# A change to a kernel

A Trainium2 kernel in raw Bass. Each change is traced through the code before it is run; then its result is given, and at the end why.

## The inputs

From the reference program:

~~~python
kernel_name = 'mk_gps_d1_gnn_r8_853ba5'
~~~

The reference program's inputs, by name, type and shape:

~~~text
x: float32 [12500, 256]
src: int32 [200000]
dst: int32 [200000]
L0_gnn_w1: float32 [256, 256]
L0_gnn_b1: float32 [256]
L0_gnn_gamma: float32 [256]
L0_gnn_beta: float32 [256]
L0_gnn_w2: float32 [256, 256]
L0_gnn_b2: float32 [256]
L0_gnn_w_gcn: float32 [256, 256]
L0_gnn_b_gcn: float32 [256]
L0_mix_wq: float32 [256, 256]
L0_mix_bq: float32 [256]
L0_mix_wk: float32 [256, 256]
L0_mix_bk: float32 [256]
L0_mix_wv: float32 [256, 256]
L0_mix_bv: float32 [256]
L0_mix_wo: float32 [256, 256]
L0_mix_bo: float32 [256]
L0_ffn_W_gat: float32 [256, 16]
L0_ffn_att_src: float32 [4, 4]
L0_ffn_att_dst: float32 [4, 4]
L0_ffn_b_gat: float32 [16]
L0_ffn_ln_gamma: float32 [16]
L0_ffn_ln_beta: float32 [16]
L0_ffn_W1: float32 [4, 256, 512]
L0_ffn_b1: float32 [4, 512]
L0_ffn_W2: float32 [4, 512, 256]
L0_ffn_b2: float32 [4, 256]
L0_ffn_edge_index: int32 [2, 131072]
~~~

## The kernel

This version passes the check below. Parts that the changes do not touch are left out, as marked.

~~~python
from contextlib import ExitStack, nullcontext
import concourse.bass as bass
from concourse import mybir
F32 = mybir.dt.float32
I32 = mybir.dt.int32
U32 = mybir.dt.uint32
U16 = mybir.dt.uint16
BF16 = mybir.dt.bfloat16
ALU = mybir.AluOpType
ACT = mybir.ActivationFunctionType
AX = mybir.AxisListType
N = 12500
D = 256
P = 128
TN = 125
NT = N // TN
SUB = 4
BN = SUB * TN
NB = N // BN
# ... lines 20 to 26 left out
HALVES = 2
ROUND = BATCH * HALVES
def steps_for(edges, unit):
    most = (edges + NT * P * unit) // P
    return -(-most // ROUND) * ROUND
UNIT_GCN = 1
S_GCN = steps_for(E_GCN, UNIT_GCN)
G_GCN = -(-S_GCN // P)
NE, FF = 4, 512
MC = FF // P
GH = 4
BIG = 1e30
# ... lines 39 to 44 stand in the diff
LIST = P * GC
LOW, TOP = 10, 17
EARLY = 21
HEAD = 2
def blocks(eng, body):
    with eng.Fori(0, NB // 2) as i:
        body(i * 2, i, 0)
        body(i * 2 + 1, i, 1)
    if NB % 2:
        body(NB - 1, NB // 2, 0)
class Mem:
    def __init__(self, nc, ctx):
        self.nc, self.ctx, self.sems, self.kept = nc, ctx, [], []
        ctx.callback(self.clear)
    def clear(self):
        if not self.sems + self.kept:
            return
        with self.nc.Block() as block:
            @block.gpsimd
            def _(pool):
                for s in self.sems + self.kept:
# ... lines 66 to 68 left out
    def sb(self, name, shape, dt=F32):
        return self.ctx.enter_context(self.nc.sbuf_tensor(name, shape, dt))
    def ps(self, name, shape, dt=F32):
        return self.ctx.enter_context(self.nc.psum_tensor(name, shape, dt))
    def sem(self, name):
        self.sems.append(self.nc.alloc_semaphore(name))
        return self.sems[-1]
    def gather_sem(self, name):
        self.kept.append(self.nc.alloc_semaphore(name))
        return self.kept[-1]
    def dram(self, name, shape, dt=F32):
        return self.nc.dram_tensor(name, shape, dt).ap()
def constants(nc, m, K):
    K.ident = m.sb("ident", [P, P])
    K.ones = m.sb("ones", [P, P])
    K.before = m.sb("before", [P, P])
    K.iota = m.sb("iota", [P, P])
    K.iota_h = m.sb("iota_h", [P, P], BF16)
    K.head = m.sb("head", [P, P])
    K.part = m.sb("part", [P, 1])
# ... lines 89 to 120 left out
def rows_in_two(sp, out, src, sem):
    for p0, p1 in ((0, 120), (120, TN)):
        sp.dma_start(out[p0:p1], src[p0:p1]).then_inc(sem, 16)
def places(nc, K, tag, n_part, cols, tile_h, cnt_all, base, place, unsorted=None):
    with ExitStack() as ctx:
# ... lines 126 to 135 left out
        counted, summed, chain, placed, marked, ranked, kept = (m.sem(tag + x) for x in (
            "_counted", "_summed", "_chain", "_placed", "_marked", "_ranked", "_kept"))
        q = slice(0, n_part)
        with nc.Block() as block:
            @block.vector
            def _(dve):
                with where(dve, unsorted):
# ... lines 143 to 164 left out
                    def keep(t, e, r):
                        dve.wait_ge(ranked, t + 1)
                        dve.wait_ge(kept, t + 1)
                        dve.sem_inc(passed, 1)
                        dve.copy_predicated(place_f[q], eq[q, e], run[q, r]).then_inc(kept, 1)
                    dve.sem_inc(kept, 1)
# ... lines 171 to 173 left out
                    with dve.Fori(0, (NT - 4) // 6) as i:
                        for j in range(6):
                            t = i * 6 + j
                            dve.wait_ge(kept, t + 1)
                            mark(t + 2, (j + 2) % 3)
                            sum_up(t + 1, (j + 1) % 3, (j + 1) % 2)
                            keep(t, j % 3, j % 2)
                    for t in range((NT - 4) // 6 * 6, NT):
                        dve.wait_ge(kept, t + 1)
# ... lines 183 to 186 left out
                        keep(t, t % 3, t % 2)
                    dve.wait_ge(kept, NT + 1)
# ... lines 189 to 199 left out
class Scatter:
# ... lines 201 to 206 left out
    def run(self, pool, first, rounds):
        q = self.q
        def one(i, h):
            c = (i + first) * (BATCH * HALVES) + h * BATCH
# ... lines 211 to 235 left out
    K.unsorted = m.sb("unsorted", [1, 1], I32)
    K.gcn_pay = m.sb("gcn_pay", [P, GCN_C, 2], I32)
    K.gcn_tile = m.sb("gcn_tile", [P, GCN_C], BF16)
    K.gcn_node = m.sb("gcn_node", [P, GCN_C], BF16)
# ... lines 240 to 245 left out
        after = m.sb("after", [P, 1], I32)
# ... lines 247 to 301 left out
def first_half(nc, K, A):
# ... lines 303 to 306 left out
    with ExitStack() as ctx:
# ... lines 308 to 311 left out
        b1c = m.sb("b1c", [P, KC])
        b2c = m.sb("b2c", [P, KC])
        b2r = m.sb("b2r", [P, KC, P])
        on = K.so_x[:, 0, 0:TN * HB].bitcast(BF16).rearrange("p (s n b) -> p s n b", s=2, b=HB)
        ot = K.so_x[:, 1, 0:NT * HB].bitcast(BF16).rearrange("p (s b n) -> p s b n", s=2, b=HB)
        number = K.so_own[:, 0:TN * HB // 2].bitcast(BF16).rearrange("p (n b) -> p n b", b=HB)
        xin = m.sb("a_xin", [P, 3, SUB, D])
        xn = m.sb("a_xn", [P, 2, SUB, D])
        xnT = m.sb("a_xnT", [P, 2, KC, BN])
        st6 = m.sb("a_st6", [P, 2, SUB, 6])
        mv = m.sb("a_mv", [P, 2, SUB, 2])
        rs = m.sb("a_rs", [P, 2, SUB, 2])
        stats = m.sb("a_stats", [P, KC, NB, 6])
        by_tile = m.sb("a_by_tile", [P, TN])
        deg = m.sb("a_deg", [P, NT])
        pdeg = m.ps("a_pdeg", [P, 2, P])
        ptr = m.ps("a_ptr", [P, KC, 512])
        ph = m.ps("a_ph", [P, KC, 512])
        pw = m.ps("a_pw", [P, 512])
        pb = m.ps("a_pb", [P, 512])
        (w_s, both_s, numbered, node_s, tile_s, used, st_s, mv_s, eps_s, root_s, rec_s, xn_s, turned, xnT_s, h_s, hT_s,
         stat_s, deg_s, v) = (m.sem("a_" + s) for s in (
             "w", "both", "numbered", "node", "tile", "used", "st", "mv", "eps", "root", "rec", "xn", "turned", "xnT",
             "h", "hT", "stat", "deg", "v"))
        x_in = [m.sem(f"a_x_in{s}") for s in range(3)]
        stored = [m.sem(f"a_stored{s}") for s in range(2)]
        q = slice(0, TN)
        def hT(k):
            return K.acc[:].rearrange("p (k j) f -> p k (j f)", j=SUB)[:, k, 0:KC * BN].rearrange("p (c n) -> p c n", c=KC)
        with nc.Block() as block:
            @block.sync
            def _(sp):
                def load(k):
                    if k >= 3:
                        sp.wait_ge(xn_s, (k - 2) * SUB)
                    rows_in_two(sp, xin[:, k % 3], A.x[k * BN:(k + 1) * BN].rearrange("(j p) f -> p j f", p=TN), x_in[k % 3])
                load(0)
                for t, a in ((w1T, A.w1T), (w2, A.w2), (wgT, A.wgT)):
                    sp.dma_start(t[:], a.rearrange("(c p) o -> p c o", p=P)).then_inc(w_s, 16)
                with nc.allow_non_contiguous_dma(reason="biases"):
                    for t, a in ((b1c, A.b1), (b2c, A.b2)):
                        sp.dma_start(t[:], a.rearrange("(c p) -> p c", p=P)).then_inc(w_s, 16)
                load(1)
                load(2)
                for k in range(NB):
                    if k + 3 < NB:
                        load(k + 3)
                    sp.wait_ge(xnT_s, (k + 1) * KC)
                    sp.dma_start(K.xnT_d[k], xnT[:, k % 2]).then_inc(stored[k % 2], 16)
                for s in range(2):
                    sp.wait_ge(stored[s], 16 * ((NB + 1 - s) // 2))
            @block.tensor
            def _(pe):
                def degrees(r):
                    pe.wait_ge(node_s, r + 1)
                    pe.wait_ge(tile_s, r + 1)
                    for b in range(HB):
                        mm = pe.matmul(pdeg[0:NT, 0, q], ot[0:c, r % 2, b], on[0:c, r % 2, :, b], start=r == 0 and b == 0,
                                       stop=r == rounds - 1 and b == HB - 1)
                    mm.then_inc(used, 1)
                def turn(k):
                    pe.wait_ge(xn_s, (k + 1) * SUB)
                    if k:
                        pe.wait_ge(xnT_s, k * KC)
                    for ch in range(KC):
                        for j in range(SUB):
# ... lines 378 to 407 left out
                pe.wait_ge(deg_s, 1)
                pe.transpose(pdeg[q, 1, 0:NT], by_tile[0:NT], K.ident[0:NT, 0:NT]).then_inc(both_s, 1)
                pe.wait_ge(deg_s, 3)
                pe.matmul(pb[:, D:D + NT], K.ones[q], K.degree[q], start=True, stop=True).then_inc(both_s, 1)
            @block.scalar
            def _(act):
# ... lines 414 to 418 left out
                for k in range(NB):
# ... lines 420 to 427 left out
                    for o in range(KC):
                        act.wait_ge(h_s, k * KC + o + 1)
                        act.activation(hT(k)[:, o], ph[:, o, 0:BN], ACT.Identity, bias=b1c[:, o:o + 1]).then_inc(hT_s, 1)
                act.wait_ge(deg_s, 2)
                act.activation(deg[q], deg[q], ACT.Sqrt).then_inc(root_s, 1)
            @block.vector
            def _(dve):
                def onehot(r):
# ... lines 436 to 438 left out
                    dve.tensor_tensor(on[0:c, r % 2], number[0:c], K.gcn_node[0:c, cols].unsqueeze(1).to_broadcast([c, TN, HB]),
                                      ALU.is_equal).then_inc(node_s, 1)
                    wide = [c, HB, NT]
                    dve.tensor_tensor(ot[0:c, r % 2], K.iota_h[0:c, 0:NT].unsqueeze(1).to_broadcast(wide),
                                      K.gcn_tile[0:c, cols].unsqueeze(2).to_broadcast(wide), ALU.is_equal).then_inc(tile_s, 1)
# ... lines 444 to 453 left out
                def normalise(k):
                    s = k % 2
                    dve.wait_ge(root_s, k + 1)
                    dve.reciprocal(rs[q, s, :, 0], rs[q, s, :, 1]).then_inc(rec_s, 1)
                    dve.wait_ge(rec_s, k + 1)
                    if k >= 2:
                        dve.wait_ge(turned, (k - 1) * KC)
                    for j in range(SUB):
                        dve.tensor_scalar(xn[q, s, j], xin[q, k % 3, j], mv[q, s, j, 0:1], rs[q, s, j, 0:1],
                                          ALU.subtract, ALU.mult).then_inc(xn_s, 1)
                def of_h(k):
                    for o in range(KC):
                        dve.wait_ge(hT_s, k * KC + o + 1)
                        dve.bn_stats(stats[:, o, k], hT(k)[:, o]).then_inc(stat_s, 1)
                dve.tensor_copy(number, K.iota_h[:, 0:TN].unsqueeze(2).to_broadcast([P, TN, HB])).then_inc(numbered, 1)
                dve.wait_ge(numbered, 1)
                onehot(0)
                statistics(0)
                normalise(0)
                for k in range(NB):
                    if k:
                        onehot(k * each)
                    if k + 1 < NB:
                        statistics(k + 1)
                    onehot(k * each + 1)
                    if k + 1 < NB:
                        normalise(k + 1)
                    onehot(k * each + 2)
# ... lines 482 to 488 left out
                dve.tensor_copy(by_tile[0:NT], pdeg[0:NT, 0, q]).then_inc(deg_s, 1)
                of_h(NB - 1)
                dve.wait_ge(both_s, 3)
                dve.tensor_scalar(deg[q], pdeg[q, 1, 0:NT], 1.0, None, ALU.add).then_inc(deg_s, 1)
                dve.tensor_copy(K.degree[q], pdeg[q, 1, 0:NT]).then_inc(deg_s, 1)
                dve.wait_ge(stat_s, NB * KC)
# ... lines 495 to 499 left out
                dve.reciprocal(K.dinv[q], deg[q]).then_inc(v, 1)
# ... lines 501 to 504 left out
def table_rows(nc, K, A):
    with ExitStack() as ctx:
# ... lines 507 to 517 left out
        G = G_GCN
# ... lines 519 to 529 left out
        first = m.sb("t_first", [P, G])
# ... lines 531 to 539 left out
        def hT(k):
            return K.acc[:].rearrange("p (k j) f -> p k (j f)", j=SUB)[:, k, 0:KC * BN].rearrange("p (c n) -> p c n", c=KC)
        with nc.Block() as block:
            @block.sync
            def _(sp):
# ... lines 545 to 547 left out
                for k in range(NB):
# ... lines 549 to 556 left out
                    rows_in_two(sp, K.table[k * BN:(k + 1) * BN].rearrange("(j p) f -> p j f", p=TN),
# ... lines 558 to 568 left out
            def _(pe):
# ... lines 570 to 586 left out
                for k in range(NB):
                    product(k)
                    if k in at:
                        turn(at.index(k))
            @block.scalar
            def _(act):
# ... lines 593 to 595 left out
                def relu(k):
                    if k >= 2:
                        act.wait_ge(px_s, (k - 1) * 2)
                    for c in range(KC):
                        act.activation(r[:, k % 2, c], hT(k)[:, c], ACT.Relu, bias=shift[:, c:c + 1],
                                       scale=scale[:, c:c + 1]).then_inc(relu_s, 1)
                def rows(k):
# ... lines 603 to 607 left out
                for k in range(NB):
                    if k + 1 < NB:
                        relu(k + 1)
                    rows(k)
            @block.vector
            def _(dve):
# ... lines 614 to 640 left out
                st = step[:].unsqueeze(2).to_broadcast(both)
                done(dve.tensor_tensor(ended[:], ch_end[:].unsqueeze(1).to_broadcast(both), st, ALU.is_le))
                done(dve.tensor_tensor(mine[:], ch_start[:].unsqueeze(1).to_broadcast(both), st, ALU.is_le))
                done(dve.tensor_tensor(mine[:], mine[:], ended[:], ALU.subtract))
                done(dve.tensor_tensor(mine[:], mine[:], over[:].unsqueeze(1).to_broadcast(both), ALU.mult))
                done(dve.tensor_reduce(first[:], mine[:], AX.X, ALU.add))
                done(dve.scalar_tensor_tensor(first[:], step[:], float(P), first[:], ALU.mult, ALU.add))
# ... lines 648 to 650 left out
                ins = dve.tensor_scalar(first_i[:], first[:], float(E_GCN), None, ALU.min)
# ... lines 652 to 662 left out
                def take(g):
                    dve.wait_ge(turned, g + 1)
                    dve.tensor_copy(K.gcn_srcT[:, g * P:(g + 1) * P], ptr[:, g % 2, 0]).then_inc(used, 1)
                    dve.tensor_copy(K.gcn_dstT[:, g * P:(g + 1) * P], ptr[:, g % 2, 1]).then_inc(used, 1)
                for k in range(NB):
                    for a in range(2):
# ... lines 669 to 672 left out
                        dve.tensor_tensor(tmp[q, k % 2, two], px[q, k % 2, two],
                                          K.b_both[q].unsqueeze(1).to_broadcast([TN, 2, D]), ALU.add).then_inc(tmp_s, 1)
                    if k + 1 in at:
                        split_up(at.index(k + 1))
                    if k - 1 in at:
                        take(at.index(k - 1))
# ... lines 679 to 683 left out
def gather_mix(nc, K, A):
    RING, HB = 4, 16
    with ExitStack() as ctx:
        m = Mem(nc, ctx)
        rows = m.sb("g_rows", [P, RING, 4, D])
# ... lines 689 to 747 left out
        first = m.sb("so_first", [P, 4])
# ... lines 749 to 761 left out
        K.goes, K.opens, K.cut = (flat[:, 4 * HALF - (i + 1) * GC:4 * HALF - i * GC] for i in range(3))
        K.gat_src = own[:, 0:GC].bitcast(U32)
        with nc.Block() as block:
            @block.gpsimd
            def _(pool):
                pool.iota(loops, [[-1, HALF]], base=E_GAT - 1, channel_multiplier=-HALF).then_inc(made, 1)
                pool.iota(odd[:], [[1, 1]], base=0, channel_multiplier=1).then_inc(made, 1)
                for g in range(S_GCN // 4):
                    if g >= RING:
                        pool.wait_ge(mm_s, 2 * (g - RING + 1))
                    for j in range(4):
                        pool.indirect_dma_start(out=rows[:, g % RING, j], out_offset=None, in_=K.table,
# ... lines 774 to 777 left out
            def _(sp):
# ... lines 779 to 782 left out
                sp.dma_start(bv, A.bv.rearrange("(a c o) -> a c o", a=1, c=KC).to_broadcast([P, KC, P])).then_inc(w_s, 16)
# ... lines 784 to 788 left out
                def load(k):
                    if k >= 2:
                        sp.wait_ge(kv_s, (k - 1) * SUB)
                    sp.dma_start(xnT[:, k % 2], K.xnT_d[k]).then_inc(in_n[k % 2], 16)
                def load2(k):
# ... lines 794 to 798 left out
                    rows_in_two(sp, xo[:, k % 2], A.x[k * BN:(k + 1) * BN].rearrange("(j p) f -> p j f", p=TN), in_x[k % 2])
                load(0)
                load(1)
                for k in range(NB):
                    sp.wait_ge(qf_s, (k + 1) * KC)
                    sp.dma_start(K.qT_d[k], qf[:, k % 2]).then_inc(out_q[k % 2], 16)
                    if k + 2 < NB:
                        load(k + 2)
# ... lines 807 to 811 left out
                for k in range(NB):
# ... lines 813 to 820 left out
                    rows_in_two(sp, K.pre_d[k], xo[:, k % 2], out_x[k % 2])
# ... lines 822 to 827 left out
            def _(pe):
                def gathered(p):
                    g, j = divmod(p, 2)
# ... lines 831 to 835 left out
                    for b in range(2):
                        mm = pe.matmul(ps[q, p % 4, b], hot[:, g % 4, 2 * j + b], rows[:, g % RING, 2 * j + b],
# ... lines 838 to 912 left out
                def degrees(i):
                    r, b0 = divmod(4 * i, HB)
# ... lines 915 to 965 left out
                for p in range(SLOTS):
                    gathered(p)
                    k, r = divmod(p - MIX1, W1)
# ... lines 969 to 976 left out
                    k, r = divmod(p - MIX2, W2)
# ... lines 978 to 989 left out
            def _(act):
# ... lines 991 to 1065 left out
                for p in range(SLOTS):
                    k, r = divmod(p - MIX1, W1)
# ... lines 1068 to 1072 left out
                    k, r = divmod(p - MIX2, W2)
# ... lines 1074 to 1078 left out
            def _(dve):
                def build(g):
# ... lines 1081 to 1083 left out
                    dve.tensor_tensor(hot[:, g % 4], K.iota[:, q].unsqueeze(1).to_broadcast(shape),
                                      K.gcn_dstT[:, 4 * g:4 * g + 4].unsqueeze(2).to_broadcast(shape), ALU.is_equal
# ... lines 1086 to 1106 left out
                def middle(i):
# ... lines 1108 to 1114 left out
                    if i == 2:
# ... lines 1116 to 1121 left out
                        dve.tensor_tensor(zc[:], mask[:], kvs[:, :, P:P + 1].to_broadcast([P, KC, 8]), ALU.mult).then_inc(mid_s, 1)
# ... lines 1123 to 1152 left out
                def degrees(i):
                    r, at = divmod(i, W3)
# ... lines 1155 to 1159 left out
                    if at == 0:
                        dve.tensor_tensor(on[:, r % 2], number, node_h[:, cols].unsqueeze(1).to_broadcast([P, TN, HB]),
                                          ALU.is_equal).then_inc(node_s, 1)
                    else:
                        wide = [P, HB, NT]
                        dve.tensor_tensor(ot[:, r % 2], K.iota_h[:, 0:NT].unsqueeze(1).to_broadcast(wide),
                                          tile_h[:, cols].unsqueeze(2).to_broadcast(wide), ALU.is_equal).then_inc(tile_s, 1)
                def numbers(i):
# ... lines 1168 to 1174 left out
                    if i == 2:
                        dve.tensor_copy(number[:], K.iota_h[:, q].unsqueeze(2).to_broadcast([P, TN, HB])).then_inc(id_s, 1)
                        dve.wait_ge(id_s, 4)
                def sorter():
# ... lines 1179 to 1196 left out
                    step(dve.tensor_scalar(o16[:, :, 0], loops, float(N - 1), None, ALU.min), wait=False)
# ... lines 1198 to 1260 left out
                def lists():
# ... lines 1262 to 1279 left out
                    then(dve.tensor_reduce(first[:, 0:1], col, AX.X, ALU.min))
                    yield
                    then(dve.tensor_scalar(K.whole[:], first[:, 0:1], float(GC), -BIG, ALU.is_lt, ALU.mult))
                    then(dve.tensor_scalar(first[:, 0:1], first[:, 0:1], float(GC), None, ALU.min))
                    then(dve.scalar_tensor_tensor(first[:, 1:2], K.part[:], float(GC), first[:, 0:1], ALU.mult, ALU.add))
                    then(dve.tensor_scalar(first[:, 2:3], K.part[:], float(1 - GC), float(LIST + 1), ALU.mult, ALU.add))
                    then(dve.tensor_scalar(first[:, 3:4], first[:, 0:1], 0.5, None, ALU.is_lt))
                    then(dve.tensor_tensor(first[:, 2:3], first[:, 2:3], first[:, 3:4], ALU.mult))
                    then(dve.scalar_tensor_tensor(K.gat_head[:, 1:2], first[:, 1:2], -1.0, first[:, 2:3], ALU.add, ALU.add))
# ... lines 1289 to 1300 left out
                for p in range(SLOTS):
# ... lines 1302 to 1306 left out
                    k, r = divmod(p - MIX1, W1)
# ... lines 1308 to 1313 left out
                    k, r = divmod(p - MIX2, W2)
# ... lines 1315 to 1342 left out
def second_norm(nc, K, A):
    with ExitStack() as ctx:
# ... lines 1345 to 1356 left out
        trow = m.sb("c_trow", [P, NT, TROW])
        ptr = m.ps("c_ptr", [P, 2, KC, 512])
        ph = m.ps("c_ph", [P, 2, 512])
        S = {n: m.sem("c_" + n) for n in (
            "w", "x1", "st", "mv", "eps", "root", "rec", "xf", "turned", "xfT", "h", "h_sb", "prod", "row", "trow", "out", "pass")}
# ... lines 1362 to 1364 left out
        with nc.Block() as block:
            @block.sync
            def _(sp):
                sp.dma_start(wg[:], A.W_gat.rearrange("(c p) o -> p c o", p=P)).then_inc(S["w"], 16)
                for n, a in enumerate((A.att_src, A.att_dst)):
                    sp.dma_start(att[:, n], a.rearrange("(o h) e -> o (h e)", o=1).to_broadcast([P, GW])
                                 ).then_inc(S["w"], 16)
                def load(k, i, s):
                    sp.wait_ge(S["x1"], k * SUB + SUB)
                    for p0, p1 in ((0, 120), (120, TN)):
                        sp.dma_start(pre[p0:p1, s], K.pre_d[bass.ds(k, 1)].rearrange("a p j f -> p (a j) f")[p0:p1]
                                     ).then_inc(l_in[s], 16)
# ... lines 1377 to 1383 left out
                                 ).then_inc(xf_s[s], 16)
                load(0, 0, 0)
                load(1, 0, 1)
                with sp.Fori(0, (NB - 3) // 2) as i:
                    for s in range(2):
                        load(i * 2 + 2 + s, i + 1, s)
                        store(i * 2 + s, i, s)
                load(NB - 1, 0, 0)
                store(NB - 3, 0, 0)
                store(NB - 2, 0, 1)
                store(NB - 1, 0, 0)
                for s in range(2):
# ... lines 1396 to 1402 stand in the diff
                dve.sem_inc(S["x1"], 2 * SUB)
                dve.wait_ge(S["w"], 16 * 3)
                def statistics(k, i, s):
                    dve.wait_ge(l_in[s], i * 32 + 32)
                    dve.wait_ge(x1_s[s], i * 32)
                    for j in range(SUB):
                        t = k * SUB + j
                        dve.scalar_tensor_tensor(x1[0:TN, s, j], K.acc[0:TN, bass.ds(t, 1), :].rearrange("p a f -> p (a f)"),
                                                 K.dinv[0:TN, bass.ds(t, 1)], pre[0:TN, s, j], ALU.mult, ALU.add
                                                 ).then_inc(S["x1"], 1)
                    dve.wait_ge(S["x1"], k * SUB + 3 * SUB)
                    for j in range(SUB):
# ... lines 1415 to 1441 left out
                dve.tensor_copy(trow[0:TN, :, 0:GW], hg[0:TN]).then_inc(S["row"], 1)
                for a, out in ((0, trow[0:TN, :, GW:ROW]), (1, trow[0:TN, :, ROW:TROW])):
                    dve.tensor_tensor(prod[0:TN], hg[0:TN], att[0:TN, a].unsqueeze(1).to_broadcast(shape), ALU.mult
# ... lines 1445 to 1448 left out
                dve.sem_inc(S["trow"], 1)
# ... lines 1450 to 1485 left out
class Expert:
# ... lines 1487 to 1490 left out
        self.b2 = m.sb("f_b2", [P, NE, D])
        self.xfT = m.sb("f_xfT", [P, 2, KC, BN])
        self.hh = m.sb("f_hh", [P, 2, MC, BN])
    def up(self, pe, ph, s, e, o):
        for c in range(KC):
            mm = pe.matmul(ph[:, o, 0:BN], self.w1[:, e, c, o * P:(o + 1) * P], self.xfT[:, s, c],
                           start=c == 0, stop=c == KC - 1)
        return mm
    def down(self, pe, py, e, j):
        for c in range(MC):
            mm = pe.matmul(py[0:TN, e % 2, j // 2, (j % 2) * D:(j % 2 + 1) * D], self.hh[:, e % 2, c, j * TN:(j + 1) * TN],
# ... lines 1502 to 1515 stand in the diff
        e_ = m.sb("n_e", [P, GH, W])
        mx = m.sb("n_mx", [P, 2, GH, W + 1])
        wf = m.sb("n_wf", [P, 2, GH, W])
        x = m.sb("n_x", [P, GW, W])
        o_ = m.sb("n_o", [P, 2, W, TROW])
        x1 = m.sb("p_x1", [P, 2, SUB, D])
        xb = m.sb("p_xb", [P, SUB, D])
        ob = m.sb("p_ob", [P, 2, SUB, NE, D])
        ph = m.ps("p_ph", [P, MC, 512])
        py = m.ps("p_py", [P, 2, 2, 512])
        head_s, v, exp_s, max_s, eaten, zeroed = (m.sem("n_" + s) for s in ("head", "v", "exp", "max", "eaten", "zeroed"))
        w_s, up_s, hh_s, down_s, xb_s, ob_s = (m.sem("p_" + s) for s in ("w", "up", "hh", "down", "xb", "ob"))
# ... lines 1528 to 1531 left out
        kept = [m.sem(f"p_kept{s}") for s in range(2)]
        TO_EXP, ALL = 15, 36
        OBS = NE * 2
        with nc.Block() as block:
            @block.gpsimd
            def _(pool):
                pool.indirect_dma_start(out=first[:], out_offset=None, in_=K.gtab,
                                        in_offset=bass.IndirectOffsetOnAxis(ap=K.gat_head[:, 0:1], axis=0)
                                        ).then_inc(head_s, 16)
                for c in range(chunks):
                    if c >= 3:
                        pool.wait_ge(eaten, c - 2)
                    for j in range(W):
                        pool.indirect_dma_start(out=rows[:, c % 3, j], out_offset=None, in_=K.gtab,
                                                in_offset=bass.IndirectOffsetOnAxis(
                                                    ap=K.gat_src[:, c * W + j:c * W + j + 1], axis=0)
                                                ).then_inc(got[c % 3], 16)
            @block.sync
            def _(sp):
                def load(k):
                    s = k % 2
                    if k >= 2:
                        sp.wait_ge(up_s, (k - 1) * NE * MC)
                    sp.dma_start(X.xfT[:, s], K.xfT_d[k].rearrange("p c n -> p c n")).then_inc(in_x[s], 16)
                    if k >= 2:
                        sp.wait_ge(xb_s, (k - 1) * NE)
                    rows_in_two(sp, x1[:, s], K.x1_d[k], in_1[s])
                def keep(c):
                    sp.wait_ge(v, (c + 1) * ALL)
                    sp.wait_ge(max_s, c + 1)
                    sp.dma_start(K.gout[0:LIST].rearrange("(p c) f -> p c f", p=P)[:, c * W:(c + 1) * W], o_[:, c % 2]
                                 ).then_inc(stored[c % 2], 16)
                for e in range(NE):
                    sp.dma_start(X.w1[:, e], A.W1[e].rearrange("(c p) o -> p c o", p=P)).then_inc(w_s, 16)
                    sp.dma_start(X.w2[:, e], A.W2[e].rearrange("(c p) o -> p c o", p=P)).then_inc(w_s, 16)
                    sp.dma_start(X.b2[:, e], A.b2f[e:e + 1].to_broadcast([P, D])).then_inc(w_s, 16)
                    with nc.allow_non_contiguous_dma(reason="biases"):
                        sp.dma_start(X.b1[:, e], A.b1f[e].rearrange("(c p) -> p c", p=P)).then_inc(w_s, 16)
                load(0)
# ... lines 1571 to 1584 stand in the diff
                    sp.wait_ge(kept[s], 32 * ((EARLY + 1 - s) // 2))
                sp.wait_ge(zeroed, 17)
            @block.tensor
            def _(pe):
                pe.wait_ge(w_s, 64 * NE)
                def up(k, e):
                    for o in range(MC):
                        n = k * (NE * MC) + e * MC + o
                        if n >= MC:
                            pe.wait_ge(hh_s, n - MC + 1)
                        X.up(pe, ph, k % 2, e, o).then_inc(up_s, 1)
                def down(k, e):
                    pe.wait_ge(hh_s, k * (NE * MC) + (e + 1) * MC)
                    if k or e >= 2:
                        pe.wait_ge(ob_s, k * OBS + (e - 1) * 2)
                    for j in range(SUB):
                        X.down(pe, py, e, j).then_inc(down_s, 1)
                for k in range(EARLY):
# ... lines 1603 to 1609 left out
            def _(dve):
# ... lines 1611 to 1616 left out
                def to_exponents(c):
                    s, q, span = c % 3, c % 2, slice(c * W, (c + 1) * W)
                    by_col = rows[:, s].rearrange("p w f -> p f w")
                    opens, cut = (t[:, span].unsqueeze(1).to_broadcast([P, GH, W]) for t in (K.opens, K.cut))
                    if c == 0:
                        step(dve.memset(mx[:, q, :, 0:1], -BIG))
                        dve.wait_ge(head_s, 16)
                    else:
                        step(dve.tensor_copy(mx[:, q, :, 0:1], mx[:, 1 - q, :, W:W + 1]))
                    dve.wait_ge(got[s], 16 * W * (c // 3 + 1))
                    step(dve.tensor_tensor(am[:], by_col[:, ROW:TROW], opens, ALU.mult))
                    for h in range(GH):
                        last = first[:, ROW + h:ROW + h + 1] if c == 0 else ad[:, 1 - q, h, W - 1:W]
                        step(dve.tensor_tensor_scan(ad[:, q, h], K.goes[:, span], am[:, h], last, ALU.mult, ALU.add),
                             wait=h == GH - 1)
                    step(dve.tensor_tensor(e_[:], ad[:, q], by_col[:, GW:ROW], ALU.add))
                    step(dve.scalar_tensor_tensor(e_[:], e_[:], 0.2, e_[:], ALU.mult, ALU.max))
                    dve.wait_ge(max_s, max(c - 1, 0))
                    for h in range(GH):
                        step(dve.tensor_tensor_scan(mx[:, q, h, 1:W + 1], K.cut[:, span], e_[:, h], mx[:, q, h, 0:1],
                                                    ALU.add, ALU.max), wait=h == GH - 1)
                    step(dve.tensor_tensor(wf[:, 0], e_[:], mx[:, q, :, 1:W + 1], ALU.subtract), wait=False)
                    step(dve.tensor_tensor(wf[:, 1], mx[:, q, :, 0:W], cut, ALU.add))
                    step(dve.tensor_tensor(wf[:, 1], wf[:, 1], mx[:, q, :, 1:W + 1], ALU.subtract), wait=False)
                    assert n[0] == c * ALL + TO_EXP
                def sums(c):
                    s, q = c % 3, c % 2
                    by_col = rows[:, s].rearrange("p w f -> p f w")
                    dve.wait_ge(exp_s, c + 1)
                    heads = [P, GH, NE, W]
                    step(dve.tensor_tensor(x[:].rearrange("p (h e) w -> p h e w", h=GH),
                                           by_col[:, 0:GW].rearrange("p (h e) w -> p h e w", h=GH),
                                           wf[:, 0].unsqueeze(2).to_broadcast(heads), ALU.mult))
                    dve.sem_inc(eaten, 1)
                    if c >= 2:
                        dve.wait_ge(stored[q], 16 * (c // 2))
                    for g in range(ROW):
                        h = g // NE if g < GW else g - GW
                        step(dve.tensor_tensor_scan(o_[:, q, :, g], wf[:, 1, h], x[:, g] if g < GW else wf[:, 0, h],
                                                    0.0 if c == 0 else o_[:, 1 - q, W - 1, g:g + 1], ALU.mult, ALU.add),
                             wait=g == ROW - 1)
                    assert n[0] == (c + 1) * ALL
                def take(k, e):
                    s = k % 2
                    if e == 0:
                        dve.wait_ge(in_1[s], 32 * (k // 2 + 1))
                        if k >= 2:
                            dve.wait_ge(kept[s], 32 * (k // 2))
                    if k or e:
                        dve.wait_ge(ob_s, k * OBS + e * 2)
                    dve.tensor_tensor(xb[0:TN], x1[0:TN, s], X.b2[0:TN, e].unsqueeze(1).to_broadcast([TN, SUB, D]), ALU.add
                                      ).then_inc(xb_s, 1)
                    dve.wait_ge(xb_s, k * NE + e + 1)
                    for a in range(2):
                        pair = slice(2 * a, 2 * a + 2)
                        dve.wait_ge(down_s, (k * NE + e) * SUB + 2 * a + 2)
                        dve.tensor_tensor(ob[0:TN, s, pair, e], py[0:TN, e % 2, a].rearrange("p (j f) -> p j f", j=2),
# ... lines 1674 to 1687 stand in the diff
                step(dve.tensor_copy(K.tail[:, 0], o_[:, q, W - 1, 0:ROW]))
                step(dve.tensor_copy(K.tail[:, 1, 0:GW].rearrange("p (h e) -> p h e", h=GH),
                                     mx[:, q, :, W:W + 1].to_broadcast([P, GH, NE])))
                step(dve.tensor_copy(K.tail[:, 1, GW:ROW], mx[:, q, :, W]))
                step(dve.tensor_copy(K.tail[:, 2], K.whole[:].to_broadcast([P, ROW])))
            @block.scalar
            def _(act):
                def gelu(k, e):
                    if k or e >= 2:
                        act.wait_ge(down_s, (k * NE + e - 1) * SUB)
                    for o in range(MC):
                        act.wait_ge(up_s, k * (NE * MC) + e * MC + o + 1)
                        act.activation(X.hh[:, e % 2, o], ph[:, o, 0:BN], ACT.Gelu, bias=X.b1[:, e, o:o + 1]).then_inc(hh_s, 1)
                def chunk(c):
                    act.wait_ge(v, c * ALL + TO_EXP)
                    act.activation(wf[:], wf[:], ACT.Exp).then_inc(exp_s, 1)
                    if c >= 2:
                        act.wait_ge(stored[c % 2], 16 * (c // 2))
# ... lines 1706 to 1717 stand in the diff
        m = Mem(nc, ctx)
        ends = m.sb("f_ends", [P, 3, P])
        mx = m.sb("f_mx", [P, P + 1])
        sums = m.sb("f_sums", [P, P + 1])
        wf = m.sb("f_wf", [P, 2, P])
        x = m.sb("f_x", [P, P])
        carry = m.sb("f_carry", [P, 2, ROW])
        row = m.sb("f_row", [P, TROW])
        new = m.sb("f_new", [P, TROW])
        two = m.sb("f_two", [P, 2, GH])
        part = m.sb("f_part", [P, 2, ROW])
# ... lines 1729 to 1733 left out
        with nc.Block() as block:
# ... lines 1735 to 1749 left out
            def _(pe):
# ... lines 1751 to 1754 left out
                pe.transpose(pb[:, 0], sums[r, 0:P], K.ident[r, r])
# ... lines 1756 to 1763 left out
            def _(dve):
# ... lines 1765 to 1771 left out
                step(dve.memset(sums[r, 0:1], 0.0), wait=False)
# ... lines 1773 to 1780 left out
                step(dve.tensor_tensor_scan(sums[r, 1:P + 1], wf[r, 1], x[r], 0.0, ALU.mult, ALU.add), wait=False)
# ... lines 1782 to 1785 left out
                step(dve.tensor_tensor(new[:, ROW:TROW], carry[:, 1, GW:ROW], row[:, ROW:TROW], ALU.max))
                step(dve.tensor_tensor(two[:, 0], carry[:, 1, GW:ROW], new[:, ROW:TROW], ALU.subtract), wait=False)
                step(dve.tensor_tensor(two[:, 1], row[:, ROW:TROW], new[:, ROW:TROW], ALU.subtract), wait=False)
                dve.wait_ge(exp_s, 2)
                for a, t in enumerate((carry[:, 0], row[:, 0:ROW])):
                    step(dve.tensor_tensor(part[:, a, 0:GW].rearrange("p (h e) -> p h e", h=GH),
                                           t[:, 0:GW].rearrange("p (h e) -> p h e", h=GH),
                                           two[:, a].unsqueeze(2).to_broadcast([P, GH, NE]), ALU.mult), wait=False)
# ... lines 1794 to 1796 left out
def finale(nc, K, A):
    late, ready = list(range(EARLY, NB)), list(range(EARLY))
    parts = len(late) * NE
    ahead = [HEAD + (EARLY - HEAD) * (n + 1) // parts for n in range(parts)]
    order = [("ready", i) for i in range(HEAD if parts else EARLY)]
# ... lines 1802 to 1804 left out
    RING = 3
    with ExitStack() as ctx:
# ... lines 1807 to 1816 left out
        ob = m.sb("z_ob", [P, RING, SUB, NE, D])
# ... lines 1818 to 1820 left out
        py = m.ps("z_py", [P, 2, 2, 512])
# ... lines 1822 to 1831 left out
        with nc.Block() as block:
            @block.sync
            def _(sp):
                def out_rows(k):
                    return A.out[k * BN:(k + 1) * BN].rearrange("(j p) f -> p j f", p=TN)
                def load_late(i):
# ... lines 1838 to 1843 left out
                    rows_in_two(sp, y[:, s], K.x1_d[late[i]], in_y[s])
                def load_early(i):
# ... lines 1846 to 1848 left out
                    rows_in_two(sp, ob[:, s], K.o_d[ready[i]], in_o[s])
                def store_late(i):
                    sp.wait_ge(y_s, (i + 1) * NY)
                    rows_in_two(sp, out_rows(late[i]), y[:, i % 2], out_y[i % 2])
                def store_early(i):
                    sp.wait_ge(sum_s, (i + 1) * NO)
                    rows_in_two(sp, out_rows(ready[i]), part[:, i % RING], out_o[i % RING])
                for n, a in enumerate((A.b_gat, A.ln_gamma, A.ln_beta)):
                    sp.dma_start(row[:, n], a.rearrange("(a o) -> a o", a=1).to_broadcast([P, GW])).then_inc(row_s, 16)
# ... lines 1858 to 1899 left out
            def _(act):
                def gelu(i, e):
                    n = i * NE + e
                    if n >= 2:
                        act.wait_ge(down_s, (n - 1) * SUB)
                    for o in range(MC):
                        act.wait_ge(up_s, n * MC + o + 1)
                        act.activation(X.hh[:, e % 2, o], ph[:, o, 0:BN], ACT.Gelu, bias=X.b1[:, e, o:o + 1]).then_inc(hh_s, 1)
                def first_part(i):
# ... lines 1909 to 1912 left out
                    for j in range(SUB):
                        t = ready[i] * SUB + j
                        act.activation(part[q, s, j], ob[q, s, j, 0], ACT.Copy, scale=K.gate[q, t, 0:1]).then_inc(part_s, 1)
# ... lines 1916 to 1919 left out
                for n in range(min(2, parts)):
                    gelu(0, n)
                act.wait_ge(gated, 1)
                for kind, i in order:
                    if kind == "ready":
                        first_part(i)
                    elif 2 <= i + 1 < parts:
                        gelu((i + 1) // NE, (i + 1) % NE)
            @block.vector
            def _(dve):
# ... lines 1930 to 1934 left out
                def wide(ap, width=GW):
                    return ap.unsqueeze(2).to_broadcast([TN, NT, width])
                def param(r):
                    return row[q, r].unsqueeze(1).to_broadcast([TN, NT, GW])
# ... lines 1939 to 1941 left out
                step(dve.tensor_tensor(agg[q].rearrange("p t (h e) -> p t h e", h=GH),
                                       K.gsum[q, :, 0:GW].rearrange("p t (h e) -> p t h e", h=GH),
                                       den[q].unsqueeze(3).to_broadcast([TN, NT, GH, NE]), ALU.mult))
# ... lines 1945 to 1959 left out
                for e in range(NE):
                    first = True
                    for f in range(NE):
                        if f == e:
                            continue
                        out = rank[q, :, e] if first else cmp_[q]
                        step(dve.tensor_tensor(out, sc[q, :, f], sc[q, :, e], ALU.is_ge if f < e else ALU.is_gt))
                        if not first:
                            step(dve.tensor_tensor(rank[q, :, e], rank[q, :, e], cmp_[q], ALU.add))
                        first = False
# ... lines 1970 to 1995 left out
                def weigh_early(i):
                    s = i % RING
                    dve.wait_ge(part_s, (i + 1) * SUB)
                    for e in range(1, NE):
                        for j in range(SUB):
# ... lines 2001 to 2003 left out
                            dve.scalar_tensor_tensor(part[q, s, j], ob[q, s, j, e], g, part[q, s, j], ALU.mult, ALU.add
# ... lines 2005 to 2008 left out
                    else:
                        weigh_late(i // NE, i % NE)
def program(nc, A):
    with ExitStack() as ctx:
        m = Mem(nc, ctx)
        class K:
            pass
        K.gcn_pairs = m.dram("gcn_pairs", [E_GCN + P, 2], I32)
        K.xnT_d = m.dram("xnT_d", [NB, P, KC, BN])
        K.qT_d = m.dram("qT_d", [NB, P, KC, BN])
        K.xfT_d = m.dram("xfT_d", [NB, P, KC, BN])
# ... lines 2020 to 2026 stand in the diff
        K.gcn_td = m.dram("gcn_td", [G_GCN * P], I32)
        constants(nc, m, K)
        K.dinv = m.sb("dinv", [P, NT])
        K.gat_last = m.sb("gat_last", [P, NT], U32)
        K.gat_head = m.sb("gat_head", [P, 2], U32)
        K.whole = m.sb("gat_whole", [P, 1])
        K.so_x = m.sb("so_x", [P, 2, 2 * HALF])
        K.so_own = m.sb("so_own", [P, GC])
        with ExitStack() as c1:
            m1 = Mem(nc, c1)
            K.gcn_srcT = m1.sb("gcn_srcT", [P, G_GCN * P], U32)
# ... lines 2038 to 2059 left out
        K.gsum = m.sb("gsum", [P, NT, TROW])
        K.expert = Expert(m)
# ... lines 2062 to 2066 left out
        K.gate = m.sb("gate", [P, NT, NE])
# ... lines 2068 to 2078 left out
def kernel(**inputs):
# ... lines 2080 to 2092 left out
    A.out = nc.dram_tensor("out_x", (N, D), _mybir.dt.float32, kind="ExternalOutput").ap()
# ... lines 2094 to 2096 left out
~~~

## The check

Each version is built for the chip and then run in the instruction-level simulator with its race detector on. The run must end, and the outputs must be finite and agree with the reference within bounds. A version can fail by a data race, a semaphore race, a deadlock, NaN or inf, wrong values, a read of memory that it has not written, or a refusal by the build. The simulator fills memory that was never written with NaN and refuses most reads of bytes that still belong to an earlier tile.

## Change 1, to the kernel above

~~~diff
--- before.py
+++ after.py
@@ -39,6 +39,7 @@
 GW = GH * NE
 ROW = GW + GH
 TROW = ROW + GH
+TWIDE = 128
 SELF = 1 << 14
 HALF = E_GAT // P
 GC = -(-(E_GAT + N) // P)
@@ -1396,7 +1397,7 @@
                     sp.wait_ge(x1_s[s], 32 * ((NB + 1 - s) // 2))
                     sp.wait_ge(xf_s[s], 16 * ((NB + 1 - s) // 2))
                 sp.wait_ge(S["trow"], 1)
-                sp.dma_start(K.gtab.rearrange("(t p) f -> p t f", p=TN), trow[0:TN]).then_inc(S["out"], 16)
+                sp.dma_start(K.gtab.rearrange("(t p) f -> p t f", p=TN)[:, :, 0:TROW], trow[0:TN]).then_inc(S["out"], 16)
                 sp.wait_ge(S["out"], 16)
             @block.vector
             def _(dve):
@@ -1502,14 +1503,15 @@
                            self.w2[:, e, c], start=c == 0, stop=c == MC - 1, skip_group_check=True)
         return mm
 def gat_experts(nc, K, A):
-    W = 102
+    W = 34
     chunks = GC // W
-    at_block = [3, 5, 8, 10, 12, 15, 17, 19]
+    units = EARLY * NE
+    at_unit = [4 + 31 * c // 10 for c in range(chunks) if 5 + 31 * c // 10 < units]
     with ExitStack() as ctx:
         m = Mem(nc, ctx)
         X = K.expert
-        rows = m.sb("n_rows", [P, 3, W, TROW])
-        first = m.sb("n_first", [P, TROW])
+        rows = m.sb("n_rows", [P, 3, W, TWIDE])
+        first = m.sb("n_first", [P, TWIDE])
         zero = m.sb("n_zero", [P, TROW])
         am = m.sb("n_am", [P, GH, W])
         ad = m.sb("n_ad", [P, 2, GH, W])
@@ -1571,14 +1573,16 @@
                 load(1)
                 sp.wait_ge(zeroed, 1)
                 sp.dma_start(K.gout[LIST:LIST + P], zero[:]).then_inc(zeroed, 16)
-                for k in range(EARLY):
-                    if k + 2 < EARLY:
-                        load(k + 2)
-                    sp.wait_ge(ob_s, (k + 1) * OBS)
-                    rows_in_two(sp, K.o_d[k], ob[:, k % 2], kept[k % 2])
-                    if k in at_block:
-                        keep(at_block.index(k))
-                for c in range(len(at_block), chunks):
+                for u in range(units):
+                    if u - 1 in at_unit:
+                        keep(at_unit.index(u - 1))
+                    k, e = divmod(u, NE)
+                    if e == NE - 1:
+                        if k + 2 < EARLY:
+                            load(k + 2)
+                        sp.wait_ge(ob_s, (k + 1) * OBS)
+                        rows_in_two(sp, K.o_d[k], ob[:, k % 2], kept[k % 2])
+                for c in range(len(at_unit), chunks):
                     keep(c)
                 for s in range(2):
                     sp.wait_ge(stored[s], 16 * ((chunks + 1 - s) // 2))
@@ -1674,14 +1678,13 @@
                                           xb[0:TN, pair], ALU.add).then_inc(ob_s, 1)
                 dve.memset(zero[:], 0.0).then_inc(zeroed, 1)
                 dve.wait_ge(w_s, 64 * NE)
-                for k in range(EARLY):
-                    for e in range(NE):
-                        take(k, e)
-                        if k in at_block and e == 0:
-                            to_exponents(at_block.index(k))
-                        if k in at_block and e == 2:
-                            sums(at_block.index(k))
-                for c in range(len(at_block), chunks):
+                for u in range(units):
+                    take(*divmod(u, NE))
+                    if u - 1 in at_unit:
+                        sums(at_unit.index(u - 1))
+                    if u in at_unit:
+                        to_exponents(at_unit.index(u))
+                for c in range(len(at_unit), chunks):
                     to_exponents(c)
                     sums(c)
                 q = (chunks - 1) % 2
@@ -1706,12 +1709,11 @@
                     act.copy(o_[:, c % 2, :, ROW:TROW].rearrange("p w h -> p h w"), mx[:, c % 2, :, 1:W + 1]
                              ).then_inc(max_s, 1)
                 act.wait_ge(w_s, 64 * NE)
-                for k in range(EARLY):
-                    for e in range(NE):
-                        gelu(k, e)
-                        if k in at_block and e == 1:
-                            chunk(at_block.index(k))
-                for c in range(len(at_block), chunks):
+                for u in range(units):
+                    gelu(*divmod(u, NE))
+                    if u - 1 in at_unit:
+                        chunk(at_unit.index(u - 1))
+                for c in range(len(at_unit), chunks):
                     chunk(c)
 def gat_finish(nc, K):
     with ExitStack() as ctx:
@@ -2020,7 +2022,7 @@
         K.pre_d = m.dram("pre_d", [NB, TN, SUB, D])
         K.x1_d = m.dram("x1_d", [NB, TN, SUB, D])
         K.table = m.dram("table", [N, D])
-        K.gtab = m.dram("gtab", [N, TROW])
+        K.gtab = m.dram("gtab", [N, TWIDE])
         K.gout = m.dram("gout", [LIST + P, TROW])
         K.o_d = m.dram("o_d", [EARLY, TN, SUB, NE, D])
         K.list_d = m.dram("list_d", [2 * E_GAT])
~~~

### Trace

1. Hunks in order.
   - Constant `TWIDE = 128` is added. `GW = GH * NE = 16`, `ROW = 20`, `TROW = 24`.
   - `second_norm`: the store to `K.gtab` goes to the slice `[:, :, 0:TROW]`, from `trow[0:TN]`.
   - `gat_experts`: `W` goes from 102 to 34, `at_block` becomes `at_unit` over `units = EARLY * NE = 84`, and `rows` and `first` become `TWIDE` wide.
   - SP loop: per unit, with `keep` at `u - 1 in at_unit` and block loads and stores at `e == NE - 1`.
   - DVE loop: `take`, then `sums`, then `to_exponents`. ACT loop: `gelu`, then `chunk`.
   - `program`: `K.gtab` is `[N, TWIDE]`.

2. Does 34 divide `GC`? The lines giving `E_GAT` are left out. Since 102 = 3 * 34, any whole number of old chunks is three times as many new ones. A value of 131072 would give `GC = 1122`, so 33 chunks. The fixed list of 8 blocks is consistent with 11 old chunks, and 33 is used below.

3. `at_unit`: 4, 7, 10, 13, 16, 19, 22, 25, 28, 31, 35, and so on. The condition `5 + 31 * c // 10 < 84` holds up to c = 25, where the unit is 81. So there are 26 entries, with gaps of 3 or 4. The last `sums`, `chunk` and `keep` inside the loop fall at u = 82, which exists. Chunks 26 to 32 go to the tail loops on all three engines, so no chunk is skipped or doubled.

4. Do the step counts still match? `to_exponents` does 1 + 1 + 4 + 2 + 4 + 3 = 15 steps. `sums` does 1 + 20 = 21. Both asserts hold for every `c`, because neither count depends on `W`, and DVE runs `sums(c)` before `to_exponents(c + 1)` with gaps of at least 3.

5. Can the three engines wait in a ring? First trip: DVE does `take(4)`, then `to_exponents(0)`, raising `v` to 15. ACT does `gelu(5)`, then `chunk(0)`, which waits for `c * ALL + TO_EXP = 15`. DVE does `take(5)`, which needs `down(5)` and hence `gelu(5)`, already ahead of `chunk(0)` on ACT. Then `sums(0)` waits `exp_s >= 1`. SP at u = 5 does `keep(0)`, waiting `v >= 36` and `max_s >= 1`. All of these lie behind finished work.

6. A middle trip, c = 10, unit 35. `to_exponents(10)` waits `max_s >= 9`, so chunks 0 to 8; chunk 8 is at unit 29. At unit 36, `sums(10)` waits `stored[0] >= 80`, meaning keeps 0, 2, 4, 6, 8, and `keep(8)` is at SP unit 29. Before that SP needs the block stores up to u = 27, so `take(27)`. At u = 35 (k = 8, e = 3), `load(10)` waits `up_s >= 9 * 16` and `xb_s >= 36`, the 36th being `take(35)`. Block 10 begins at unit 40. No wait points forward, although the PE loop itself is left out; its printed `up` and `down` wait only on `hh_s` and `ob_s` of earlier units, and its input loads are the ones just traced.

7. The end: `keep(32)` waits `v >= 33 * 36 = 1188`, met by `sums(32)`. The closing waits are `stored[0] >= 16 * 17` and `stored[1] >= 16 * 16`, for 17 even and 16 odd chunks. These are exact.

8. Reuse of `wf`, `mx`, `o_`: `chunk(c)` reads `wf` before `exp_s` reaches c + 1, and `sums(c)` waits for that before the next `to_exponents` writes. `mx` has two slots guarded by `dve.wait_ge(max_s, max(c - 1, 0))`; the column-0 write ahead of it touches a column that the ACT copy `1:W + 1` does not read. `o_` is guarded by `stored` on both writers. That suspicion closes.

9. Gather slots: `got[s]` rises 16 * 34 per chunk, and DVE waits `16 * W * (c // 3 + 1)`. Chunk c + 3 is gathered into the slot only after `eaten >= c + 1`, which is raised after the last read of `rows`. So no later gather can fill the count early.

10. Space in bytes per partition. `rows` goes from 29376 to 52224 and `first` from 96 to 512, together +23264. `am`, `ad`, `e_`, `mx`, `wf`, `x`, `o_` go from 39200 to 13088, which is −26112. The net is −2848, so this phase shrinks.

11. The views: `by_col[:, ROW:TROW]` is `[P, 4, 34]` with steps 1 and 128; `am`, `e_` and `x` match in shape. `last` uses `first[:, 20:24]`. Every compute read of `rows` and `first` stays in columns 0 to 23, as far as the printed lines show.

12. Who writes the gathered bytes? The only printed write of `K.gtab` is `K.gtab.rearrange("(t p) f -> p t f", p=TN)[:, :, 0:TROW], trow[0:TN]`. This covers columns 0 to 23 of all 12500 rows. Columns 24 to 127 have no writer in any printed line, and the diff adds none. `K.gtab` comes from `m.dram`, an internal tensor, so nothing supplies a value from outside.

13. Who reads them? `pool.indirect_dma_start(out=first[:], ..., in_=K.gtab, ...)` fills 128 columns per index, and so does `out=rows[:, c % 3, j]`. Each descriptor therefore fetches 512 bytes, of which 416 were never written. The Trainium skill gives 512 B as the smallest line-rate transfer, which explains the width but not the contents. Before the change, the row was 24 wide and fully stored.

14. Does any line make these bytes harmless? No arithmetic touches them, so the outputs would stay finite and right. But the gather itself is a read of DRAM the kernel has not written, carrying the simulator's NaN fill into SBUF, and the check counts a read of unwritten memory as a failure. No zeroing of `gtab` stands in front: the `zero` buffer goes only to `K.gout[LIST:LIST + P]`.

15. Weighing: schedule, counts, slots and space all close. What remains is the read of columns 24 to 127 of `gtab`, certain on every schedule from the first gather into `first`. The uncertainty is whether a DMA that only carries unwritten bytes nobody computes with is refused. The forecast is a failure by reading never-written memory.

Verdict before the run: it reads memory that it has not written, or goes out of bounds (chance of passing: 42 in 100).

### Result

The version produced NaN or inf.

~~~text
NonfiniteError: gtab has 13312 nan elements, 81.25% of the runs that the gather moves
~~~

## Trying a fix

Steps 12 to 14 found it: 13312 is 128 gathered rows times the 104 columns from `TROW` to `TWIDE`, and 104 of 128 is 81.25%. A repair must store finite values there before the gathers; narrowing the gather would undo the 512-byte row.

~~~diff
--- before.py
+++ after.py
@@ -1397,7 +1397,11 @@
                     sp.wait_ge(x1_s[s], 32 * ((NB + 1 - s) // 2))
                     sp.wait_ge(xf_s[s], 16 * ((NB + 1 - s) // 2))
+                sp.dma_start(K.gtab.rearrange("(t p) f -> p t f", p=TN)[:, :, TROW:TWIDE],
+                             K.ones[0:TN, 0:TWIDE - TROW].unsqueeze(1).to_broadcast([TN, NT, TWIDE - TROW])
+                             ).then_inc(S["out"], 16)
+                sp.wait_ge(S["out"], 16)
                 sp.wait_ge(S["trow"], 1)
                 sp.dma_start(K.gtab.rearrange("(t p) f -> p t f", p=TN)[:, :, 0:TROW], trow[0:TN]).then_inc(S["out"], 16)
-                sp.wait_ge(S["out"], 16)
+                sp.wait_ge(S["out"], 32)
             @block.vector
             def _(dve):
~~~

The two stores cover columns 24 to 127 and 0 to 23 of all 12500 rows, and both finish before the block ends. `K.ones` is already a matmul operand on these 125 partitions, so its values are likely all written, and no space is added. The stores run one after the other, with counts 16 and 32. Risks are the broadcast SBUF source and a fault in the finer chunk schedule that the NaN check hid; both look small. Chance of passing: 86 in 100.

The patched version passed the check.

The run confirms that finite values in columns 24 to 127 of `K.gtab` clear the message; the patched version was not run on a chip. No printed line computes with these columns, so by the printed lines the added store only quiets the check: it replaces arbitrary bytes that nothing uses with ones. That `K.ones` is filled rested on left-out lines; the NaN test now passes. The first `sp.wait_ge(S["out"], 16)` gives up the overlap of two stores to disjoint columns. It is more order than the data need.

## Why change 1 failed

The deciding rule comes from the message: the source runs of an indirect gather are tested for NaN, whether or not anything computes with them. Before the change `K.gtab` was `[N, TROW]`, and its store covered every column that the gathers moved.

On a chip the 104 columns would hold arbitrary bytes that no printed line uses, so only the checker objects (not run).

The trace in hindsight. The forecast named the right cause, but the reported form differs: step 15's "failure by reading never-written memory" was met as a NaN test on the gathered runs, not as a refused read. Steps 12 and 13 decided it. The chunk, semaphore and space counts recompute as stated.

Step 15's doubt, whether bytes that nobody computes with are tested, is settled: they are. Step 14's claim that outputs would stay finite was not shown by the failing run. The 33 chunks of steps 2, 3 and 7 rest on an unprinted `E_GAT`, a guess. Step 6 left the PE loop open, and step 11 rests on printed reads only.

Step 6 also misstates one wait: `down` waits `hh_s` up to `(e + 1) * MC`, which includes its own unit, so not only earlier units. The `gelu` of that unit is still ahead of it, so no ring follows.

The patched version ran to its end with right outputs, which settles the PE loop for the simulator. It does not show the chunk count, and with finite values in the columns it does not show that no left-out line reads them. No second fault was named.

To carry over. When an indirect gather moves runs of a DRAM table, as after a widening like this one, check that every column that it moves holds finite values in the gathered rows before the gather, even columns that nothing computes with, because this check tests whole gathered runs for NaN.
